# A change to a kernel

A Trainium2 kernel in raw Bass. Each change is traced through the code before it is run; then its result is given, and at the end why.

## The inputs

From the reference program:

~~~python
kernel_name = 'mk_gnn_ffn_d2_gnn_r8_3bb911'
~~~

The reference program's inputs, by name, type and shape:

~~~text
x: float32 [12500, 256]
src: int32 [212500]
dst: int32 [212500]
edge_weight: float32 [212500]
L0_gnn_W1: float32 [256, 64]
L0_gnn_b1: float32 [64]
L0_gnn_W2: float32 [64, 32]
L0_gnn_b2: float32 [32]
L0_gnn_Wd1: float32 [32, 64]
L0_gnn_bd1: float32 [64]
L0_gnn_Wd2: float32 [64, 256]
L0_gnn_bd2: float32 [256]
L0_ffn_sW1: float32 [256, 256]
L0_ffn_sb1: float32 [256]
L0_ffn_sW2: float32 [256, 128]
L0_ffn_sb2: float32 [128]
L0_ffn_sW3: float32 [128, 256]
L0_ffn_sb3: float32 [256]
L0_ffn_eW1: float32 [4, 256, 128]
L0_ffn_eb1: float32 [4, 128]
L0_ffn_eW2: float32 [4, 128, 64]
L0_ffn_eb2: float32 [4, 64]
L0_ffn_eW3: float32 [4, 64, 256]
L0_ffn_eb3: float32 [4, 256]
L0_ffn_gW: float32 [256, 4]
L0_ffn_gb: float32 [4]
L1_gnn_W: float32 [256, 256]
L1_gnn_attn_l: float32 [8, 32]
L1_gnn_attn_r: float32 [8, 32]
L1_ffn_attention_mask: float32 [8, 1, 1, 512]
L1_ffn_wr: float32 [256, 1]
L1_ffn_br: float32 [1]
L1_ffn_w1: float32 [256, 1024]
L1_ffn_b1: float32 [1024]
L1_ffn_w2: float32 [1024, 256]
L1_ffn_b2: float32 [256]
~~~

## The kernel

This version passes the check below. Parts that the changes do not touch are left out, as marked.

~~~python
import numpy as np
import concourse.bass as bass
from concourse import mybir
from contextlib import ExitStack
F32, BF16, I32 = mybir.dt.float32, mybir.dt.bfloat16, mybir.dt.int32
ALU, ACT, AX = mybir.AluOpType, mybir.ActivationFunctionType, mybir.AxisListType
P = 128
N, D = 12500, 256
E = 212500
TILES = -(-E // P)
TB = -(-TILES // P)
GW = 4
WIN = -(-N // P)
GROUPS = -(-WIN // GW)
W = GROUPS * GW
# ... lines 16 to 20 left out
QUAD = 4
# ... lines 22 to 37 left out
HEADS, HD = 8, 32
# ... lines 39 to 43 left out
RW = HEADS * (HD + 1) + HEADS
# ... lines 45 to 66 left out
class Phase:
# ... lines 68 to 78 left out
    def ps(self, name, shape, dt=F32):
        return self.stack.enter_context(self.nc.psum_tensor(f"{self.name}_{name}", shape, dt))
# ... lines 81 to 112 left out
def schedule(nc, K, src, dst, ew):
    G = GROUPS
    with Phase(nc, "sch") as ph:
# ... lines 116 to 122 left out
        earlier = ph.sb("earlier", [P, TB, G + 1], BF16)
# ... lines 124 to 143 left out
        rowx = ph.ps("rowx", [P, 4, 512])
        rowp = rowx[0:1, :, :]
        colp = ph.ps("colp", [P, 512])
        tp = [ph.ps(f"tp{i}", [P, 3 * P]) for i in range(3)]
# ... lines 148 to 338 left out
def first_table(nc, K, x, w1):
    LO, HI, CHUNK, BLK = 4, 32, 64, 4
    PARTS, SLOTS_X, CHUNKS, LAG, EARLY = 3, 4, 5, 2, 3
# ... lines 342 to 358 left out
    with Phase(nc, "t1") as ph:
# ... lines 360 to 366 left out
        ew3 = ph.sb("ew3", [P, SP, PARTS], BF16)
# ... lines 368 to 372 left out
        lo_ew = [ph.sb(f"lo_ew{i}", [P, CHUNK, PARTS, LO], BF16) for i in range(2)]
        spread = ph.sb("spread", [P, TOTAL, PARTS, LO])
# ... lines 375 to 378 left out
        pd = [ph.ps(f"pd{i}", [P, 512]) for i in range(2)]
        px = [ph.ps(f"px{i}", [P, 2, GW * P]) for i in range(2)]
        pm = [ph.ps(f"pm{i}", [P, GW, CH1]) for i in range(2)]
        pw = pm[0][:, :, :].rearrange("p w c -> p (w c)")[:, 0:W]
# ... lines 383 to 432 left out
        def _(dve):
# ... lines 434 to 450 left out
            def hots(u):
# ... lines 452 to 459 left out
                own.then(tt(lo_ew[h][:, :, :, :], lo_hot[h][:, :, :].unsqueeze(2).to_broadcast([P, CHUNK, PARTS, LO]),
                            ew3[:, at, :].unsqueeze(3).to_broadcast([P, CHUNK, PARTS, LO]), ALU.mult))
# ... lines 462 to 495 left out
            own.then(ts(deg[:, :], pw, 1.0, None, ALU.add))
# ... lines 497 to 507 left out
        def _(pe):
            def sums(u):
# ... lines 510 to 512 left out
                for half in range(2):
# ... lines 514 to 516 left out
                    for j in range(half_sets):
                        at = slice((half * half_sets + j) * n, (half * half_sets + j + 1) * n)
                        width = n * PARTS * LO
# ... lines 520 to 564 left out
            for i in range(SB):
                ins = nc.tensor.matmul(pw, partT[:, i // BLK, i % BLK, :, :].rearrange("p x l -> p (x l)"), woh[:, i, :],
# ... lines 567 to 569 left out
        def _(act):
# ... lines 571 to 575 left out
            def sums_kept(u):
                n = steps_in_set(u)
                half_sets = CHUNK // n // 2
                for half in range(2):
                    use, at = use_of(u, half), first_set(u) + half * half_sets
                    act.wait_ge(pd_done, use + 1)
                    sums = pd[use % 2][:, 0:half_sets * n * PARTS * LO].rearrange("q (j k a) -> q j k a", k=n,
                                                                                 a=PARTS * LO)
# ... lines 584 to 665 left out
def first_sum(nc, K, b1, w2):
    RING, C, PARTS, AHEAD = 4, CH1, 4, 3
# ... lines 668 to 672 left out
    assert SECTIONS % PARTS == 0 and QUADS % RING == 0
    with Phase(nc, "conv1") as ph:
        rows = ph.sb("rows", [P, SLOTS, C])
        hot = ph.sb("hot", [P, PARTS, SECT, P])
        stored = [ph.sem(f"stored{h}") for h in range(PARTS)]
# ... lines 678 to 684 left out
        pm = [ph.ps(f"pm{i}", [P, QUAD, C]) for i in range(RING)]
        pt, pv = ph.ps("pt", [CH1, GW * P]), ph.ps("pv", [P, GW, CH2])
# ... lines 687 to 695 left out
        def _(act):
            def sections(at, until):
                for section in range(at, until):
                    part, lap = section % PARTS, section // PARTS
                    if section >= PARTS:
                        act.wait_ge(stored[part], lap * 16)
                        act.wait_ge(mm_done, (section - PARTS + 1) * SECT)
# ... lines 703 to 729 left out
            for h in range(PARTS):
                act.wait_ge(stored[h], SECTIONS // PARTS * 16)
# ... lines 732 to 736 left out
        def _(sp):
            def keys(shift):
                return K.keyd[P + shift:P + shift + SP * P].rearrange("(b p e) -> p b e", p=P, e=P)
            segs = P // HEADS
            flag_stores = [(K.fld.rearrange("(b p) e -> p b e", p=P), flb[:, :, :]),
                           (K.thd[0, :].rearrange("(b p) -> p b", p=P), th[:, 0, :])]
            for i in range(segs):
                at = K.thd[1, :].rearrange("(b g s) -> s g b", g=HEADS, s=segs)[segs - 1 - i]
# ... lines 745 to 759 left out
        def _(dve):
# ... lines 761 to 772 left out
            def weigh(q):
                s = q * QUAD
                dve.wait_ge(arrived, q + 1)
                r = rows[:, s % SLOTS:s % SLOTS + QUAD, :]
                tt(r, r, K.ew[:, s:s + QUAD].unsqueeze(2).to_broadcast([P, QUAD, C]), ALU.mult).then_inc(weighted, 1)
            def sums(t, at, n):
                for i in range(at, at + n):
                    q, s = t * TURN_QUADS + i, t * (TURN_QUADS * QUAD) + i * QUAD
                    ws = quad_windows(dve, K, q)
                    if q + 1 < QUADS:
                        weigh(q + 1)
# ... lines 784 to 808 left out
            weigh(0)
# ... lines 810 to 822 left out
        def _(pe):
            def products(t, at, n):
                for i in range(at, at + n):
# ... lines 826 to 828 left out
                    for k in range(QUAD):
                        ins = nc.tensor.matmul(pm[i % RING][:, k, :], hot[:, q * QUAD // SECT % PARTS, (q * QUAD + k) % SECT, :],
# ... lines 831 to 852 left out
def nodes(nc, K, a):
    RING = QUAD
# ... lines 855 to 858 left out
    BANKS, PARTS = 3, 3
    G5 = NE + 1
    ROWS = PARTS * PARTS * G5
    WC, H1 = D + 2 * HEADS, HD + 1
    C = CH2
    with Phase(nc, "nod") as ph:
# ... lines 865 to 881 left out
        b3p = ph.sb("b3p", [G5, PARTS, D], BF16)
        place = ph.sb("place", [G5, PARTS, PARTS, PARTS, G5], BF16)
# ... lines 884 to 899 left out
        gp = ph.sb("gp", [P, GW, PARTS, PARTS, G5], BF16)
# ... lines 901 to 903 left out
        pw = ph.sb("pw", [P, 2, WC])
# ... lines 905 to 907 left out
        pm = [ph.ps(f"pm{i}", [P, QUAD, C]) for i in range(2)]
        px = ph.ps("px", [P, 2, GW * P])
        big = ph.ps("big", [P, GW, 512])
# ... lines 911 to 923 left out
        (ring_done, ring_kept, lg_done, shifted, exped, gated, exped2, weighed, g5_done, g5t_kept, gb_done, e2t_kept,
         out_done, f_done, f_kept, f_stored) = (
            ph.sem(x) for x in ("ring_done ring_kept lg_done shifted exped gated exped2 weighed g5_done g5t_kept "
# ... lines 927 to 933 left out
        def _(sp):
# ... lines 935 to 958 left out
            put(pw[:, :, 0:D], a["L1_gnn_W"].rearrange("(k p) c -> p k c", p=P))
# ... lines 960 to 974 left out
        def _(pe):
# ... lines 976 to 1022 left out
            def gates_turned(n):
                pe.wait_ge(weighed, n + 1)
# ... lines 1025 to 1053 left out
            def projected(n):
                pe.wait_ge(xt_kept, n * 2 + 2)
                for i in range(GW):
                    for k in range(2):
                        ins = mm(big[:, i, 0:WC], xt[:, k, i * P:(i + 1) * P], pw[:, k, :], start=(k == 0),
# ... lines 1059 to 1063 left out
            for j in range(PARTS):
                mm(po[0:ROWS, 0, :], at_row(j), b3p[:, j, :], start=(j == 0), stop=(j == PARTS - 1))
# ... lines 1066 to 1106 left out
        def _(act):
# ... lines 1108 to 1130 left out
            def segment(n, lap, j, more):
# ... lines 1132 to 1143 left out
                act.activation(ex[:, :, :], gt[:, :, :], ACT.Exp).then_inc(exped, 1)
                for m in range(L1):
                    rect(n, m, h1[:, m, :], sb1[:, m:m + 1] if m < 2 else eb1[:, m - 2:m - 1])
                    if m == 2:
                        act.wait_ge(gated, n + 1)
                        act.activation(ex[:, :, :], dif[:, :, :], ACT.Exp).then_inc(exped2, 1)
# ... lines 1150 to 1159 left out
                heads = ft[:, :, 0:HEADS * H1].rearrange("p w (h d) -> p w h d", d=H1)
                act.activation(heads[:, :, :, 0:HD], big[:, :, 0:D].rearrange("p w (h d) -> p w h d", d=HD), ACT.Copy)
                act.activation(K.a2[:, ds(g * GW, GW), :], big[:, :, D + HEADS:WC], ACT.Copy)
                act.activation(ft[:, :, HEADS * H1:RW], big[:, :, D:D + HEADS], ACT.Copy).then_inc(f_kept, 1)
# ... lines 1164 to 1170 left out
        def _(dve):
# ... lines 1172 to 1183 left out
            for j in range(PARTS):
                own.did(dve.tensor_copy(place[:, j, j, :, :],
                                        K.ident[0:G5, 0:G5].unsqueeze(1).to_broadcast([G5, PARTS, G5])))
# ... lines 1187 to 1190 left out
            own.then(dve.memset(ft[:, :, 0:HEADS * H1].rearrange("p w (h d) -> p w h d", d=H1)[:, :, :, HD], 1.0))
            dve.wait_ge(loaded, 16 * LOADS)
            for j in range(PARTS):
                own.then(dve.tensor_copy(b3p[:, j, :], b3[:, :]))
                if j < PARTS - 1:
                    own.then(tt(b3[:, :], b3[:, :], b3p[:, j, :], ALU.subtract))
            dve.sem_inc(parted, 1)
            for i in range(2):
                own.then(tt(pr[:, :, :], pw[:, :, 0:D], at[:, i, :].unsqueeze(1).to_broadcast([P, 2, D]), ALU.mult))
                own.then(dve.tensor_reduce(pw[:, :, D + i * HEADS:D + (i + 1) * HEADS],
# ... lines 1201 to 1204 left out
            def weigh(q):
                s = q * QUAD
                dve.wait_ge(arrived, q + 1)
                r = rows[:, s % SLOTS:s % SLOTS + QUAD, :]
                tt(r, r, K.ew[:, s:s + QUAD].unsqueeze(2).to_broadcast([P, QUAD, C]), ALU.mult
                   ).then_inc(row_weighted, 1)
            def add(q, at_, n):
                for i in range(n):
                    s = q * QUAD + i * QUAD
                    if q + i + 1 < QUADS:
                        weigh(q + i + 1)
# ... lines 1216 to 1243 left out
            def gates(n):
# ... lines 1245 to 1251 left out
                own.then(dve.tensor_reduce(sm[:, :], ex[:, :, :], AX.X, ALU.add))
                own.then(dve.reciprocal(sm[:, :], sm[:, :]))
                own.then(tt(gt[:, :, :], ex[:, :, :], over(sm[:, :]), ALU.mult))
                own.did(dve.tensor_reduce(mx[:, :], gt[:, :, :], AX.X, ALU.max))
                ge, gj = gt[:, :, :].unsqueeze(3).to_broadcast(X5), gt[:, :, :].unsqueeze(2).to_broadcast(X5)
                own.did(tt(gtx[:, :, :, :], gj, ge, ALU.is_gt))
                own.then(tt(eqx[:, :, :, :], gj, ge, ALU.is_equal))
                own.did(tt(dif[:, :, :], gt[:, :, :], over(mx[:, :]), ALU.subtract))
                own.then(tt(eqx[:, :, :, :], eqx[:, :, :, :], low[:, :, :].unsqueeze(1).to_broadcast(X5), ALU.mult))
                dve.sem_inc(gated, 1)
                own.then(tt(gtx[:, :, :, :], gtx[:, :, :, :], eqx[:, :, :, :], ALU.add))
                own.then(dve.tensor_reduce(rank[:, :, :], gtx[:, :, :, :], AX.X, ALU.add))
                dve.wait_ge(exped2, n + 1)
                own.then(dve.scalar_tensor_tensor(out=gt[:, :, :], in0=rank[:, :, :], scalar=1.5, in1=ex[:, :, :],
                                                  op0=ALU.is_lt, op1=ALU.mult))
                own.then(dve.tensor_reduce(sm[:, :], gt[:, :, :], AX.X, ALU.add))
                own.then(dve.reciprocal(sm[:, :], sm[:, :]))
                own.then(tt(g5[:, :, 0:NE], gt[:, :, :], over(sm[:, :]), ALU.mult))
                left = g5
                for k in range(PARTS):
                    own.then(dve.tensor_copy(gp[:, :, :, k, :],
                                             left[:, :, :].unsqueeze(2).to_broadcast([P, GW, PARTS, G5])))
                    if k < PARTS - 1:
                        own.then(tt(gr[:, :, :], left[:, :, :], gp[:, :, 0, k, :], ALU.subtract))
                        left = gr
                dve.sem_inc(weighed, 1)
            def gated_experts(n):
                for q in range(PAIRS):
                    dve.wait_ge(gb_done, n * PAIRS + q + 1)
                    dve.wait_ge(ring_kept, n * R + BANKS + L1 + 1 + q + 1)
                    tt(e2t[:, q, :], e2[:, q, :], px[:, q, :], ALU.mult).then_inc(e2t_kept, 1)
            GATES = 17 + 5
            PER = 2 * (1 + 2 * GW + 1) + GATES
            dve.sem_inc(added, QUAD)
            weigh(0)
            add(0, 0, FIRST[0])
            start = own.start()
            def segment(n, lap, j, more):
                q, at_ = lap * TURN_QUADS + FIRST[j], FIRST[j]
                own.turn(start, n, PER)
                done = 0
                def sums(m):
                    nonlocal done
                    m = min(m, more - done)
                    add(q + done, at_ + done, m)
                    done += m
                scale(n, q)
                sums(4)
                dve.wait_ge(sig_done, n + 1)
                dve.wait_ge(x_loaded, n * 16 + 16)
                own.then(tt(xg[:, :, :], xg[:, :, :], sg[:, :, :], ALU.add))
                statistics(n, 0)
                sums(1)
                inverses(n, 0)
                sums(2)
                columns(n, 0)
                sums(1)
                gates(n)
                sums(3)
                gated_experts(n)
                sums(1)
                dve.wait_ge(out_done, n + 1)
                own.then(tt(xg[:, :, :], xg[:, :, :], po, ALU.add))
                statistics(n, 1)
                sums(1)
                inverses(n, 1)
                sums(2)
                columns(n, 1)
                sums(more)
                assert own.k == PER, own.k
            turns(dve, segment)
def attention(nc, K, wr, br, out):
    SEGS, SECTS = P // HEADS, 6
    NB, NQ, SLOTS = STEPS // SEGS, SEGS // QUAD, SECTS * SECT
    PERIOD, PARTS, LONG, LEAD = 3, 3, 9, 5
    H1 = HD + 1
    SLOT = SEGS + 1
    WIDTH = HEADS * H1
    assert PERIOD * SEGS == SLOTS and SEGS == 2 * SECT and LONG % PERIOD == 0
    done_in = [-(-STEPS * (n + 1) // (GROUPS * SEGS)) - 1 for n in range(GROUPS)]
    group_at = {done + k: (n, k) for n, done in enumerate(done_in[:-1]) for k in range(1, 5)}
    assert len(group_at) == 4 * (GROUPS - 1) and max(group_at) < NB
    with Phase(nc, "att") as ph:
        sources = K.edges[:, 0, :].bitcast(I32)
        xv = ph.sb("xv", [P, GW, D])
        spare = K.edges[:, 1, :]
        xr = spare[:, 0:GW * RN].rearrange("p (w c) -> p w c", c=RN)
        low = xr[:, :, 0:D]
        wrt, brt = spare[:, GW * RN:GW * RN + D], ph.sb("brt", [P, 1])
        th = spare[0:1, GW * RN + D:GW * RN + D + 2 * HEADS * SLOT].rearrange("a (d h s) -> a d h s", d=2, h=HEADS)
        spare2 = K.a2[0:1, :, :].rearrange("a w h -> a (w h)")
        rv, ro = (spare2[:, i * 2 * HEADS * SLOT:(i + 1) * 2 * HEADS * SLOT].rearrange(
            "a (d h s) -> a d h s", d=2, h=HEADS) for i in range(2))
        rc = spare2[:, 4 * HEADS * SLOT:4 * HEADS * SLOT + 2 * P].rearrange("a (d s h) -> a d s h", d=2, h=HEADS)
        st, rs, rs1, nm = ph.sb("st", [P, GW, 8]), ph.sb("rs", [P, GW]), ph.sb("rs1", [P, GW]), ph.sb("nm", [P, GW])
        den, dots = ph.sb("den", [P, GW, HEADS]), ph.sb("dots", [P, GW])
        rows = ph.sb("rows", [P, SLOTS, RW])
        sel = ph.sb("sel", [P, SEGS, P])
        bc = ph.sb("bc", [P, SEGS, P], BF16)
        sel_t = ph.sb("sel_t", [P, SEGS, P], BF16)
        a2b = ph.sb("a2b", [P, W, PARTS, HEADS], BF16)
        other = ph.sb("other", [P, PERIOD])
        a1 = ph.sb("a1", [P, SEGS, HEADS])
        a2 = ph.sb("a2", [P, P])
        fl = ph.sb("fl", [P, P + 2], BF16)
        mx, my = ph.sb("mx", [P, P]), ph.sb("my", [P, P])
        cc = ph.sb("cc", [P, 2])
        uv = ph.sb("uv", [P, 2, P + HEADS])
# ... lines 1360 to 1372 stand in the diff
         x_turned, fl_loaded, th_loaded, local_done, row_done, row_kept, row_scanned, carry_kept, col_done, m_ready,
         m_turned, d_ready, p_ready, f_done, chain, passed, set_up, split, c_kept, a2_kept, weights_in, x_loaded,
         divided, low_ready, exped, settled, rooted, scaled, normed, based, weighted, base_stored, rows_stored,
         copied) = (
            ph.sem(x) for x in (
                "idx_ready taken weighed mm_done added bc_loaded apart t_ready o_ready a_done a1_ready "
                "x_turned fl_loaded th_loaded local_done row_done row_kept row_scanned carry_kept col_done m_ready "
                "m_turned d_ready p_ready f_done chain passed set_up split c_kept a2_kept weights_in x_loaded "
                "divided low_ready exped settled rooted scaled normed based weighted base_stored rows_stored "
                "copied").split())
        block = ph.block()
        def blocks(eng, body):
            for b in range(NB):
                body(b // LONG, b % LONG, b < NB - 1, b < NB - 2)
        block_of = lambda turn, i: turn * LONG + i
        slot = lambda i, s: i % PERIOD * SEGS + s
        @block.sync
        def _(sp):
            def places(n):
                sp.dma_start(bc[:, :, :].rearrange("p s e -> p (s e)"),
                             K.reld[ds(n * (SEGS * P), SEGS * P)].unsqueeze(0).to_broadcast([P, SEGS * P])
                             ).then_inc(bc_loaded, 16)
            def flags(n):
                sp.dma_start(fl[:, :], K.fld[ds(n * SEGS, SEGS), :].unsqueeze(1).to_broadcast([SEGS, HEADS, P + 2])
                             ).then_inc(fl_loaded, 16)
                for d in range(2):
                    sp.dma_start(th[0:1, d, :, 1:SLOT],
                                 K.thd[d:d + 1, ds(n * SEGS, SEGS)].unsqueeze(1).to_broadcast([1, HEADS, SEGS])
                                 ).then_inc(th_loaded, 16)
            def selections(n, q):
                sp.dma_start(sel[:, q * QUAD:(q + 1) * QUAD, :].rearrange("p i n -> p (i n)"),
                             K.seld[ds(n * NQ + q, 1)].rearrange("a p f -> p (a f)")).then_inc(sel_loaded[q], 16)
            sp.dma_start(wrt, wr.rearrange("c a -> a c").to_broadcast([P, D])).then_inc(weights_in, 16)
            sp.dma_start(brt[:, :], br.unsqueeze(0).to_broadcast([P, 1])).then_inc(weights_in, 16)
            places(0)
            for q in range(NQ):
                selections(0, q)
            sp.wait_ge(set_up, 1)
            flags(0)
            sp.wait_ge(t_ready, 1)
            places(1)
            sp.wait_ge(m_ready, 1)
            flags(1)
            sp.wait_ge(t_ready, 2)
            places(2)
            def body(b, more, most, further):
                if most:
                    sp.wait_ge(m_ready, b + 2)
                    flags(b + 2)
                for q in range(NQ):
                    if q == 2 and further:
                        sp.wait_ge(t_ready, b + 3)
                        places(b + 3)
                    if more:
                        sp.wait_ge(mm_done, b * SEGS + (q + 1) * QUAD)
                        selections(b + 1, q)
            for b in range(NB):
                body(b, b < NB - 1, b < NB - 2, b < NB - 3)
        @block.gpsimd
        def _(pool):
            pool.wait_ge(idx_ready, 1)
            for n in range(STEPS // SECT):
                pool.sem_inc(taken, 1)
                for k in range(n * SECT, (n + 1) * SECT):
                    if k >= SLOTS and k % SECT == 0:
                        pool.wait_ge(mm_done, k - SLOTS + SECT)
                    pool.indirect_dma_start(out=rows[:, k % SLOTS, :], out_offset=None, in_=K.ftd,
                                            in_offset=bass.IndirectOffsetOnAxis(ap=sources[:, k:k + 1], axis=0)
                                            ).then_inc(gathered[n % SECTS], 16)
        @block.scalar
        def _(act):
# ... lines 1444 to 1449 left out
            def exponentials(n):
                act.wait_ge(divided, n + 1)
                if n > 0:
                    act.wait_ge(rows_stored, n * 16)
                act.activation(low.rearrange("p w (h d) -> p w h d", d=HD),
                               K.acc[:, ds(group_of(act, K, n) * GW, GW), :, 0:HD], ACT.Relu, scale=-1.0
                               ).then_inc(low_ready, 1)
                act.wait_ge(low_ready, n + 1)
                act.activation(low, low, ACT.Exp, scale=-1.0).then_inc(exped, 1)
            def roots(n):
                act.wait_ge(settled, n + 1)
                act.activation(rs[:, :], st[:, :, 7], ACT.Sqrt, bias=K.eps[:, 0:1]).then_inc(rooted, 1)
            def normal_rows(n):
                act.wait_ge(scaled, n + 1)
                for i in range(GW):
                    ins = act.activation(xr[:, i, 0:D], xv[:, i, :], ACT.Identity, bias=nm[:, i:i + 1],
                                         scale=rs[:, i:i + 1])
                ins.then_inc(normed, 1)
                act.wait_ge(normed, n + 1)
                for i in range(GW):
                    ins = act.activation(xv[:, i, :], xv[:, i, :], ACT.Identity, bias=nm[:, i:i + 1],
                                         scale=rs1[:, i:i + 1])
                ins.then_inc(based, 1)
                act.wait_ge(based, n + 1)
                act.dma_start(by_window(K.xnd[group_rows(n), RN:RB]), xv[:, :, :]).then_inc(base_stored, 16)
            def finished(n):
                act.wait_ge(base_stored, n * 16 + 16)
                rows_ = ds(act.value_load(K.copied[0:1, n:n + 1], min_val=0, max_val=N - GW * P), GW * P)
                if n > 0:
                    act.wait_ge(copied, n * 16)
                act.dma_start(out[rows_, :], K.xnd[rows_, RN:RB]).then_inc(copied, 16)
                if n + 1 < GROUPS:
                    fetch(n + 1)
                act.wait_ge(weighted, n + 1)
                act.dma_start(by_window(K.xnd[group_rows(n), 0:RN]), xr[:, :, :]).then_inc(rows_stored, 16)
            PIECES = {1: exponentials, 2: roots, 3: normal_rows, 4: finished}
            def attention_of(turn, i):
                use, third = divmod(i, PERIOD)
                for k in range(2):
                    j = 2 * third + k
                    act.wait_ge(gathered[j], turn * (LONG // PERIOD * SECT * 16) + (use + 1) * SECT * 16)
                    ins = act.activation(a1[:, k * SECT:(k + 1) * SECT, :],
                                         rows[:, j * SECT:(j + 1) * SECT, HEADS * H1:RW], ACT.Copy)
                ins.then_inc(a1_ready, 1)
            def distances(n):
                act.wait_ge(bc_loaded, n * 16 + 16)
                act.activation(sel_t[:, :, :], bc[:, :, :], ACT.Abs, bias=K.ncol[:, 0:1]).then_inc(apart, 1)
            def columns(n, i):
                act.wait_ge(apart, n + 1)
                act.activation(sel_t[:, :, :], sel_t[:, :, :], ACT.Relu, bias=K.ones[:, 0:1], scale=-1.0
                               ).then_inc(t_ready, 1)
                act.wait_ge(t_ready, n + 1)
                act.activation(other[:, i % PERIOD:i % PERIOD + 1], sel_t[:, 0, 0:1], ACT.Copy, bias=1.0, scale=-1.0).then_inc(o_ready, 1)
            def ends(n):
                act.wait_ge(row_done, n + 1)
                for d in range(2):
                    ends_of = rv[0:1, d, :, 1:SLOT].rearrange("a h s -> a s h")
                    ins = act.activation(ends_of if d == 0 else ends_of[:, ::-1, :],
                                         pr[:, d, :].rearrange("a (s h) -> a s h", h=HEADS), ACT.Copy)
                ins.then_inc(row_kept, 1)
            def carries(n):
                act.wait_ge(row_scanned, n + 1)
                for d in range(2):
                    into = ro[0:1, d, :, 0:SEGS].rearrange("a h s -> a s h")
                    ins = act.activation(rc[:, d, :, :], into if d == 0 else into[:, ::-1, :], ACT.Copy)
                ins.then_inc(carry_kept, 1)
                act.activation(rv[0:1, 0, :, 0], ro[0:1, 0, :, SEGS], ACT.Copy)
            def crossing(n, first=False):
                act.wait_ge(col_done, n + 1)
                if not first:
                    act.wait_ge(m_ready, n)
                act.activation(cc[:, :], pc, ACT.Copy).then_inc(c_kept, 1)
            def weights(n):
                act.wait_ge(d_ready, n + 1)
                act.activation(pe_row[:, :], df[0:1, P:P + HEADS], ACT.Exp)
                if n >= 2:
                    act.wait_ge(weighed, (n - 1) * NQ)
                act.activation(pw[:, n % 2, :], df[:, 0:P], ACT.Exp).then_inc(p_ready, 1)
            act.activation(sources[:, 0:STEPS], K.edges[:, 0, 0:STEPS], ACT.Copy).then_inc(idx_ready, 1)
            fetch(0)
            distances(0)
            columns(0, 0)
            attention_of(0, 0)
            ends(0)
            carries(0)
            crossing(0, first=True)
            weights(0)
            act.wait_ge(a_done, 1)
            distances(1)
            columns(1, 1)
            attention_of(0, 1)
            ends(1)
            carries(1)
            crossing(1)
            def body(turn, i, more, most):
                b = block_of(turn, i)
                n, m = b + 1, b + 2
                if more:
                    weights(n)
                if most:
                    act.wait_ge(a_done, n + 1)
                    distances(m)
                if most:
                    columns(m, i + 2)
                    attention_of(turn, i + 2)
                    ends(m)
                    carries(m)
                    crossing(m)
                if b in group_at:
                    group, piece = group_at[b]
                    PIECES[piece](group)
            blocks(act, body)
            for piece in range(1, 5):
                PIECES[piece](GROUPS - 1)
            act.wait_ge(copied, GROUPS * 16)
            act.wait_ge(rows_stored, GROUPS * 16)
        @block.tensor
        def _(pe):
            mm, turn_ = nc.tensor.matmul, nc.tensor.transpose
            def heads_turned(n):
                pe.wait_ge(a1_ready, n + 1)
                turn_(px, a1[:, :, :].rearrange("p s h -> p (s h)"), K.ident[:, :]).then_inc(x_turned, 1)
            def own_places(n, q):
                at = [a2b[:, ds(w, 1), :, :].rearrange("p a c h -> p (a c h)")
                      for w in quad_windows(pe, K, n * NQ + q)]
                for a in at:
                    pe.lower_ap(a)
                return at
            def own_attention(n, at):
                pe.wait_ge(t_ready, n + 1)
                pe.wait_ge(a2_kept, n + 1)
                gate(pe, passed)
                for s in range(SEGS):
                    ins = mm(pa[:, s * PARTS * HEADS:(s + 1) * PARTS * HEADS], sel_t[:, s, :], at[s], start=True,
                             stop=True)
                ins.then_inc(a_done, 1)
            def ends_turned(n):
                pe.wait_ge(local_done, n + 1)
                mm(pr[:, 0, :], mx[:, P - 1:P], K.ident[:, :], start=True, stop=True)
                mm(pr[:, 1, :], mx[:, 0:1], K.ident[:, :], start=True, stop=True).then_inc(row_done, 1)
            def carries_turned(n):
                pe.wait_ge(carry_kept, n + 1)
                for d in range(2):
                    ins = mm(pc[:, d:d + 1], rc[0:1, d, :, :].rearrange("a s h -> a (s h)"), K.ones[0:1, 0:1],
                             start=True, stop=True)
                ins.then_inc(col_done, 1)
            def maxima_turned(n):
                pe.wait_ge(m_ready, n + 1)
                pe.wait_ge(a2_kept, n + 2)
                turn_(pmx, mx[:, :], K.ident[:, :]).then_inc(m_turned, 1)
            def factor(n):
                pe.wait_ge(p_ready, n + 1)
                mm(pf, sel[0:1, 0, :], pe_row[:, :], start=True, stop=True).then_inc(f_done, 1)
            def sums(b, i, q, k0=0, k1=QUAD):
                if k0 == 0:
                    pe.wait_ge(weighed, b * NQ + q + 1)
                    pe.wait_ge(sel_loaded[q], b * 16 + 16)
                for k in range(k0, k1):
                    s = q * QUAD + k
                    pe.wait_ge(added, b * SEGS + s + 1)
                    mm(pm[(b * SEGS + s) % LEAD][:, 0:WIDTH], sel[:, s, :], rows[:, slot(i, s), 0:WIDTH],
                       start=True, stop=True).then_inc(mm_done, 1)
            pe.wait_ge(split, 1)
            for n in range(2):
                heads_turned(n)
                ends_turned(n)
                own_attention(n, [a for q in range(NQ) for a in own_places(n, q)])
# ... lines 1617 to 1629 left out
                    maxima_turned(n)
                if most:
                    at += own_places(m, 0) + own_places(m, 1)
                sums(b, i, 1)
                if most:
                    at += own_places(m, 2)
                sums(b, i, 2)
                if most:
                    at += own_places(m, 3)
                    heads_turned(m)
                sums(b, i, 3, 0, 2)
                if most:
                    ends_turned(m)
                sums(b, i, 3, 2, QUAD)
                if most:
                    own_attention(m, at)
                    carries_turned(m)
            blocks(pe, body)
        @block.vector
        def _(dve):
            own = Own(dve, chain)
            tt, scan = dve.tensor_tensor, dve.tensor_tensor_scan
            own.did(dve.memset(th[:, :, :, :], NEG))
            own.then(dve.memset(uv[:, :, P:P + HEADS], 0.0))
            dve.sem_inc(added, LEAD)
            for c in range(PARTS):
                own.then(dve.tensor_copy(a2b[:, :, c, :], K.a2[:, :, :]))
                if c < PARTS - 1:
                    own.then(tt(K.a2[:, :, :], K.a2[:, :, :], a2b[:, :, c, :], ALU.subtract))
            own.then(dve.memset(rv[:, :, :, :], NEG))
            dve.sem_inc(set_up, 1)
            dve.sem_inc(split, 1)
            dve.sem_inc(a2_kept, 1)
            def local(n):
                dve.wait_ge(fl_loaded, n * 16 + 16)
                own.wait()
                dve.wait_ge(x_turned, n + 1)
                own.then(scan(my[:, :], fl[:, 0:P], px, NEG, ALU.add, ALU.max))
                scan(mx[:, ::-1], fl[:, P:0:-1], my[:, ::-1], NEG, ALU.add, ALU.max).then_inc(local_done, 1)
            def along(n):
                dve.wait_ge(th_loaded, n * 32 + 32)
                own.wait()
                dve.wait_ge(row_kept, n + 1)
                flat = lambda r: r[0:1, :, :, :].rearrange("a d h s -> a (d h s)")
                scan(flat(ro), flat(th), flat(rv), NEG, ALU.add, ALU.max).then_inc(row_scanned, 1)
            def joined(n):
                dve.wait_ge(a_done, n + 1)
                own.then(dve.tensor_reduce(a2[:, :].rearrange("p (s h) -> p s h", h=HEADS),
                                           pa.rearrange("p (s c h) -> p s h c", c=PARTS, h=HEADS), AX.X, ALU.add))
                dve.sem_inc(a2_kept, 1)
            def whole(n):
                dve.wait_ge(c_kept, n + 1)
                own.wait()
                own.then(scan(my[:, :], fl[:, 0:P], mx[:, :], cc[:, 0:1], ALU.add, ALU.max))
                scan(mx[:, ::-1], fl[:, P:0:-1], my[:, ::-1], cc[:, 1:2], ALU.add, ALU.max).then_inc(m_ready, 1)
            def exponents(n):
                dve.wait_ge(m_turned, n + 1)
                own.wait()
                flat = a1[:, :, :].rearrange("p s h -> p (s h)")
                first, e = slice(0, HEADS), slice(P, P + HEADS)
                own.did(tt(uv[0:1, 0, e], rc[0:1, 0, 0, :], pmx[0:1, first], ALU.min))
                own.did(tt(uv[:, 0, 0:P], flat, a2[:, :], ALU.add))
                own.did(tt(uv[:, 1, 0:P], pmx, a2[:, :], ALU.add))
                own.did(tt(uv[0:1, 1, e], pmx[0:1, first], a2[0:1, first], ALU.add))
                own.wait(back=3)
                own.then(tt(uv[0:1, 0, e], uv[0:1, 0, e], a2[0:1, first], ALU.add))
                own.then(dve.scalar_tensor_tensor(out=uv[:, :, :], in0=uv[:, :, :], scalar=0.2, in1=uv[:, :, :],
                                                  op0=ALU.mult, op1=ALU.max))
                tt(df[:, :], uv[:, 0, :], uv[:, 1, :], ALU.subtract).then_inc(d_ready, 1)
            def weigh(b, i, q):
                if q == 0:
                    dve.wait_ge(p_ready, b + 1)
                s0 = slot(i, q * QUAD)
                r = rows[:, s0:s0 + QUAD, 0:WIDTH].rearrange("p s (h d) -> p s h d", d=H1)
                p = pw[:, b % 2, q * QUAD * HEADS:(q + 1) * QUAD * HEADS].rearrange("p (s h) -> p s h", h=HEADS)
                tt(r, r, p.unsqueeze(3).to_broadcast([P, QUAD, HEADS, H1]), ALU.mult).then_inc(weighed, 1)
            flat_acc = K.acc[:, :, :, :].rearrange("p w h d -> p (w h d)")
            def places(b, q):
                ws = quad_windows(dve, K, b * NQ + q)
                at = [flat_acc[:, ds(w * WIDTH, WIDTH)] for w in ws]
                counts = [b * SEGS + q * QUAD + LEAD + k for k in range(QUAD)]
                for a in at:
                    dve.lower_ap(a)
                for c in counts:
                    dve.compute_val(c)
                return at, counts
            def rescale(b, i, where):
                at, order = where
                a = at[0].rearrange("p (h d) -> p h d", d=H1)
                dve.wait_ge(o_ready, b + 1)
                dve.wait_ge(f_done, b + 1)
                dve.wait_ge(added, order[0])
                own.then(dve.scalar_tensor_tensor(out=a, in0=pf.unsqueeze(2).to_broadcast([P, HEADS, H1]),
                                                  scalar=other[:, i % PERIOD:i % PERIOD + 1], in1=a, op0=ALU.add, op1=ALU.mult))
            def add(b, q, where, k0=0, k1=QUAD):
                at, order = where
                for k in range(k0, k1):
                    dve.wait_ge(added, order[k])
                    if k % 2 == 0:
                        dve.wait_ge(mm_done, order[k] - LEAD + 2)
                    tt(at[k], at[k], pm[(order[k] - LEAD) % LEAD][:, 0:WIDTH], ALU.add).then_inc(added, 1)
            def quotients(n):
                g = group_of(dve, K, n)
                a = K.acc[:, ds(g * GW, GW), :, :]
                dve.wait_ge(added, LEAD + min(done_in[n] + 1, NB) * SEGS)
                own.then(dve.tensor_scalar(den[:, :, :], a[:, :, :, HD], 0.5, None, ALU.max))
                own.then(dve.reciprocal(den[:, :, :], den[:, :, :]))
                tt(a[:, :, :, 0:HD], a[:, :, :, 0:HD],
                   den[:, :, :].unsqueeze(3).to_broadcast([P, GW, HEADS, HD]), ALU.mult).then_inc(divided, 1)
            def sums_of_rows(n):
                a = K.acc[:, ds(group_of(dve, K, n) * GW, GW), :, 0:HD]
                heads = lambda t: t.rearrange("p w (h d) -> p w h d", d=HD)
                dve.wait_ge(exped, n + 1)
                own.then(dve.scalar_tensor_tensor(out=a, in0=a, scalar=0.0, in1=heads(low), op0=ALU.max, op1=ALU.add))
                dve.wait_ge(x_loaded, n * 16 + 16)
                own.then(dve.scalar_tensor_tensor(out=heads(xv[:, :, :]), in0=a, scalar=-1.0, in1=heads(xv[:, :, :]),
                                                  op0=ALU.add, op1=ALU.add))
            def moments(n):
                for i in range(GW):
                    own.did(dve.bn_stats(st[:, i, 0:6], xv[:, i, :]))
                own.wait()
                for i in range(GW):
                    own.did(dve.bn_aggr(st[:, i, 6:8], st[:, i, 0:6]))
                own.wait()
                dve.sem_inc(settled, 1)
            def scales(n):
                dve.wait_ge(rooted, n + 1)
                own.then(dve.reciprocal(rs[:, :], rs[:, :]))
                own.did(dve.tensor_scalar(rs1[:, :], rs[:, :], 1.0, None, ALU.add))
                own.then(dve.scalar_tensor_tensor(out=nm[:, :], in0=st[:, :, 6], scalar=-1.0, in1=rs[:, :],
                                                  op0=ALU.mult, op1=ALU.mult))
                dve.sem_inc(scaled, 1)
            def row_weights(n):
                g = group_of(dve, K, n)
                dve.wait_ge(normed, n + 1)
                if n == 0:
                    dve.wait_ge(weights_in, 32)
                junk = flat_acc[:, ds(g * (GW * WIDTH), D)]
                for i in range(GW):
                    own.wait()
                    own.did(dve.scalar_tensor_tensor(out=junk, in0=xr[:, i, 0:D], scalar=1.0, in1=wrt,
                                                     op0=ALU.mult, op1=ALU.mult, accum_out=dots[:, i:i + 1]))
                own.wait()
                own.did(dve.tensor_scalar(K.wv[:, ds(g * GW, GW)], dots[:, :], brt[:, 0:1], None, ALU.add))
                own.then(dve.tensor_scalar(xr[:, :, D], dots[:, :], brt[:, 0:1], None, ALU.add))
                dve.sem_inc(weighted, 1)
            own.did(dve.memset(K.acc[:, :, :, :], 0.0))
            local(0)
            along(0)
            joined(0)
            whole(0)
            exponents(0)
            for q in range(NQ - 1):
                weigh(0, 0, q)
            local(1)
            along(1)
            joined(1)
            def body(turn, i, more, most):
                b = block_of(turn, i)
                n, m = b + 1, b + 2
                group, piece = group_at.get(b, (None, None))
                where = places(b, 0)
                if more:
                    whole(n)
                rescale(b, i, where)
                add(b, 0, where, 0, 2)
                if more:
                    exponents(n)
                weigh(b, i, 3)
                add(b, 0, where, 2, QUAD)
                where = places(b, 1)
                add(b, 1, where, 0, 2)
                if more:
                    weigh(n, i + 1, 0)
                add(b, 1, where, 2, QUAD)
                if piece == 1:
                    quotients(group)
                if piece == 3:
                    scales(group)
                if piece == 4:
                    row_weights(group)
                where = places(b, 2)
                add(b, 2, where, 0, 2)
                if most:
                    local(m)
                if more:
                    weigh(n, i + 1, 1)
                add(b, 2, where, 2, QUAD)
                where = places(b, 3)
                if most:
                    along(m)
                add(b, 3, where, 0, 2)
                if most:
                    joined(m)
                if more:
                    weigh(n, i + 1, 2)
                add(b, 3, where, 2, QUAD)
                if piece == 1:
                    sums_of_rows(group)
                if piece == 2:
                    moments(group)
            blocks(dve, body)
            quotients(GROUPS - 1)
            sums_of_rows(GROUPS - 1)
            moments(GROUPS - 1)
            scales(GROUPS - 1)
            row_weights(GROUPS - 1)
def choose(nc, K):
    BITS, STEP = 16, 2
    TRIED = (1 << STEP) - 1
    with Phase(nc, "top") as ph:
        kb, sg, half = (ph.sb(x, [P, W], I32) for x in ("kb", "sg", "half"))
        up, low = ph.sb("up", [P, W]), ph.sb("low", [P, W])
        hits = ph.sb("hits", [P, TRIED, W])
        hit, sure, tie, rank, ones = (ph.sb(x, [P, W]) for x in ("hit", "sure", "tie", "rank", "ones"))
        cur, step, left = (ph.sb(x, [P, 1]) for x in ("cur", "step", "left"))
        cand, cnt, over = (ph.sb(x, [P, TRIED]) for x in ("cand", "cnt", "over"))
        lower = ph.sb("lower", [P, P])
        place, part, tile = (ph.sb(x, [P, W], I32) for x in ("place", "part", "tile"))
        partf = ph.sb("partf", [P, W])
        partb, tileb = ph.sb("partb", [P, W], BF16), ph.sb("tileb", [P, W], BF16)
        in_tile = ph.sb("in_tile", [P, W, PICKED], BF16)
        named = ph.sb("named", [P, W, 2, PICKED], BF16)
        in_part = ph.sb("in_part", [P, W, P], BF16)
        rowf = ph.sb("rowf", [P, PICKED])
        ptot, ptie = ph.ps("ptot", [P, TRIED]), ph.ps("ptie", [P, 2, W])
        prow = ph.ps("prow", [P, 2, PICKED])
        chain, counted, total, lower_ready, parts_ready, rows_named = (
            ph.sem(x) for x in ("chain", "counted", "total", "lower_ready", "parts_ready", "rows_named"))
        block = ph.block()
        COUNTS = 2 * (BITS // STEP) + 2
        QUARTER = W // 4
        @block.gpsimd
        def _(pool):
            pool.memset(lower[:, :], 1.0).then_inc(lower_ready, 1)
            pool.wait_ge(lower_ready, 1)
            pool.affine_select(out=lower[:, :], in_=lower[:, :], compare_op=ALU.is_gt, fill=0.0, base=0,
                               pattern=[[1, P]], channel_multiplier=-1).then_inc(lower_ready, 1)
        @block.tensor
        def _(pe):
            for r in range(COUNTS):
                pe.wait_ge(counted, r + 1)
                nc.tensor.matmul(ptot[:, :], K.ones[:, :], cnt[:, :], start=True, stop=True).then_inc(total, 1)
# ... lines 1873 to 1967 left out
def feed_forward(nc, K, w1, b1, w2, b2, out):
    M = HID // P
    RING = 4
# ... lines 1971 to 1973 left out
    with Phase(nc, "ffn") as ph:
# ... lines 1975 to 1981 left out
        ring = [ph.ps(f"ring{i}", [P, GW * P]) for i in range(RING)]
        px = ph.ps("px", [P, 2, GW * P])
        py = ph.ps("py", [P, GW, D])
# ... lines 1985 to 2073 left out
def build(nc, a, out, until=None, dump=None):
    K = Kept()
    with ExitStack() as stack:
# ... lines 2077 to 2081 left out
        K.etd = dram("edge_tiles", [TB * P, 3 * P])
        K.keyd = dram("keys", [P + SP * P + P])
        K.t1 = dram("table1", [NP, CH1])
        K.t2 = dram("table2", [NP, CH2])
        K.xd = dram("x_spilled", [NP, D])
        K.xnd = dram("x_normal", [NP, RB])
        K.ftd = dram("ft_rows", [NP, RW])
        K.fld = dram("flags", [SP, P + 2], BF16)
        K.thd = dram("crossings", [2, SP])
        K.seld = dram("selections", [STEPS // QUAD, P, QUAD * P])
        K.reld = dram("places", [SP * P], BF16)
        K.ident, K.ones, K.iota = sb("ident", [P, P]), sb("ones", [P, P]), sb("iota", [P, P])
        K.onesb, K.iotab = sb("onesb", [P, P], BF16), sb("iotab", [P, P], BF16)
        K.eps = sb("eps", [P, 1])
        K.real, K.ncol = sb("real", [P, W]), sb("ncol", [P, 1])
        K.iotaw = K.iota[:, 0:W]
        K.edges = sb("edges", [P, 2, SP])
        K.wpack = sb("wpack", [1, SP // QUAD], I32)
        K.wcol, K.order = sb("wcol", [P, SB]), sb("order", [1, GROUPS], I32)
        K.copied = sb("copied", [1, GROUPS], I32)
        K.dis = sb("dis", [P, W])
        K.a2 = sb("a2", [P, W, HEADS])
        K.moments = sb("moments", [P, 4 * W])
        K.mv = K.moments[:, 0:2 * W].rearrange("p (w c) -> p w c", c=2)
        K.rs, K.nmr = K.moments[:, 2 * W:3 * W], K.moments[:, 3 * W:4 * W]
# ... lines 2107 to 2119 left out
        K.wv, K.picked = sb("wv", [P, W]), sb("picked", [P, PICKED], I32)
        with nc.sbuf_tensor("sums", [P, W, HEADS, HD + 1], F32) as acc:
# ... lines 2122 to 2135 left out
~~~

## The check

Each version is built for the chip and then run in the instruction-level simulator with its race detector on. The run must end, and the outputs must be finite and agree with the reference within bounds. A version can fail by a data race, a semaphore race, a deadlock, NaN or inf, wrong values, a read of memory that it has not written, or a refusal by the build. The simulator fills memory that was never written with NaN and refuses most reads of bytes that still belong to an earlier tile. The race detector takes semaphore waits and drains, with what follows from them, as order. Queue order serves between TensorE's matmuls and transposes, except in the row-tile case below; on another engine it does not order a compute instruction's write after an earlier compute instruction's read, whatever the distance. It also counts as data races, when nothing orders them, two engines on one PSUM bank and 32-partition quadrant, reads included; two matmuls from different row tiles of one tiling mode into one bank and quadrant; and two Pool instructions in which different Q7 cores both read or both write the same 16 partitions, the cores being counted from each operand's start partition. A wait on an engine's compute instruction covers its earlier compute instructions. Most reads of SBUF or PSUM bytes last written under another tensor's name are refused, padding included.

## Change 1, to the kernel above

~~~diff
--- before.py
+++ after.py
@@ -1360,13 +1360,13 @@
         df = ph.sb("df", [P, P + HEADS])
         pe_row = ph.sb("pe_row", [1, HEADS])
         pm = [ph.ps(f"pm{i}", [P, 512]) for i in range(LEAD)]
-        pw = K.moments[:, 0:2 * P].rearrange("p (h c) -> p h c", h=2)
         pxr = ph.ps("pxr", [P, 3, P])
         px, pr = pxr[:, 0, :], pxr[0:1, 1:3, :]
         pma = ph.ps("pma", [P, 4, P])
         pmx, pa = pma[:, 0, :], pma[:, 1:4, :].rearrange("p a b -> p (a b)")
-        pcf = ph.ps("pcf", [P, 2 + HEADS])
+        pcf = ph.ps("pcf", [P, 2 + HEADS + 2 * P])
         pc, pf = pcf[:, 0:2], pcf[:, 2:2 + HEADS]
+        pw = pcf[:, 2 + HEADS:2 + HEADS + 2 * P].rearrange("p (h c) -> p h c", h=2)
         sel_loaded = [ph.sem(f"sel_loaded{q}") for q in range(NQ)]
         gathered = [ph.sem(f"gathered{k}") for k in range(SECTS)]
         (idx_ready, taken, weighed, mm_done, added, bc_loaded, apart, t_ready, o_ready, a_done, a1_ready,
~~~

### Trace

1. Single hunk, in order.
- The line making `pw` a view of SBUF `K.moments[:, 0:2 * P]` is removed.
- `pcf` grows from `[P, 2 + HEADS]` to `[P, 2 + HEADS + 2 * P]`, from 10 to 266 fp32.
- `pw` becomes columns 10 to 265 of `pcf`, shaped [128, 2, 128].
- Users of `pw` are `weights` on ScalarE and `weigh` on VectorE. Other users of `pcf` are `pc` (PE writes, ScalarE reads) and `pf` (PE writes, VectorE reads). No semaphore is altered.

2. Does PSUM still hold the phase? Five `pm` tensors take 2048 B each, `pxr` 3*128*4 = 1536 B, `pma` 2048 B, `pcf` 266*4 = 1064 B. Each fits a 2 KiB bank, which makes 5+1+1+1 = 8 banks. The count matches the old one, so space is settled.

3. Are the new operands legal? `act.activation(pw[:, n % 2, :], df[:, 0:P], ACT.Exp)` writes fp32 to PSUM from ScalarE, a 4-byte dtype. `weigh` is `tt(r, r, p...)` with `r` in SBUF and `p` in PSUM, so only one PSUM input. The view of 2*128 columns splits evenly. `factor` and `carries_turned` use `start=True`; that clears has_written bits over the bank, not data, and every such group is one matmul. The pw bytes therefore survive. Legality and values hold.

4. Are pw bytes written before being read? `weights(0)` writes half 0 and increments `p_ready` to 1. `weigh(0, 0, 0)` waits `p_ready >= 1`. The reuse guard for n >= 2, `act.wait_ge(weighed, (n - 1) * NQ)`, with NQ = 16/4 = 4, gives 4 for n = 2, so half 0 is rewritten after all four quads of block 0. Byte overlap is closed by that wait.

5. The bank is another matter. The Trainium skill's PSUM page says that different engines touching one bank and 32-partition quadrant together collide, even at disjoint columns. Both halves of `pw`, plus `pc` and `pf`, now share one bank over all four quadrants. The double buffering by `n % 2` separates bytes but not banks.

6. ScalarE write against VectorE read, first trip b = 0. VectorE runs `rescale(0)`, `add(0, 0, where, 0, 2)`, `exponents(1)`, then `weigh(0, 0, 3)`. `exponents(1)` ends with `.then_inc(d_ready, 1)`, bringing `d_ready` to 2. ScalarE in body 0 calls `weights(1)`: `act.wait_ge(d_ready, n + 1)` is met at 2. The `n >= 2` guard is skipped, and the Exp writes `pw[:, 1, :]`. On VectorE `weigh(0, 0, 3)` comes next; with q = 3 it does not even wait on `p_ready`, and reads `pw[:, 0, 96:128]`. Does anything order these two? The `d_ready` increment precedes `weigh(0, 0, 3)`, so ScalarE does not wait for it. VectorE next waits on `p_ready >= 2` only in `weigh(1, 1, 0)`, after the read in question. Neither direction is closed: same bank, same quadrants, one write and one read.

7. Middle trip b = 5. `weights(6)` waits `d_ready >= 7` and `weighed >= 20`. Blocks 0 to 4 give 20, so `weigh(5, 5, 3)`, which is number 24, is not covered. `exponents(6)` again precedes it. Same open pair. In the last block `more` is false, so no `weights` follows; the pair stops at b = NB-2.

8. PE write against VectorE read. `factor(0)` waits only `p_ready >= 1` and writes `pf` over 128 partitions, since `sel[0:1, 0, :]` supplies 128 columns. `weigh(0, 0, 0)` waits on the same count. Its call site lies in the left-out lines 1617 to 1629, so its exact position is not used for the finding.
`carries_turned(m)` is printed: for m = 2 it waits `carry_kept >= 3` and writes `pc`. `carry_kept` follows `along(2)` through `row_scanned`. VectorE then proceeds to `joined(2)` and `weigh(1, 1, 2)`, which reads `pw`. `joined(2)` waits `a_done >= 3`, issued by PE just before `carries_turned(2)`, so it does not cover that matmul. A second open pair.

9. Did the old location avoid this? With `pw` in SBUF, the two halves were separate bytes and the step-6 pair shared nothing. The remaining `pcf` accesses were PE writes, the ScalarE `pc` read and the VectorE `pf` read. The move is what adds the conflicts.

10. Could a deadlock or bad value come first? No wait was changed, so progress is as before. The phase builds by steps 2 and 3, and the values follow the byte order of step 4. The unordered bank accesses arise in block 0 and depend on no rare schedule, since a race detector judges ordering. Forecast: a data race in the form of a PSUM bank conflict, first among `weights` or the PE matmuls against `weigh`.

Verdict before the run: it fails with a data race (chance of passing: 3 in 100).

### Result

The version failed with a data race.

~~~text
PsumBankConflict: PSUM bank conflict (core 0): Activation WRITE(att_pcf) and the earlier DVE READ(att_pcf) both use PSUM bank 7, partitions 0-31, and nothing orders them: the earlier instruction is DVE instruction #6270 and engine Activation is only synchronized with DVE instructions through #6269.
Prior Instruction I-122262 : DVE TensorTensor out=[dt.float32@att_rows_set+3264:[[13056, 128], [272, 4], [1, 264]]] in=[dt.float32@att_rows_set+3264:[[13056, 128], [272, 4], [1, 264]], dt.float32@att_pcf_set+106:[[266, 128], [1, 32], [0, 33]]] op=AluOpType.mult  update:S[att_weighed]++1
Current Instruction I-91107 : ACT Activation out=[dt.float32@att_pcf_set+138:[[266, 128], [1, 128]]] in=[dt.float32@att_df_set:[[136, 128], [1, 128]], 0, 1, 0] func=ActivationFunctionType.Exp  update:S[att_p_ready]++1
~~~

## Trying a fix

Step 6 found it: column 106 is half 0, quad 3, read by `weigh(0, 0, 3)` (#6270); column 138 starts half 1, written by `weights(1)`, synchronized only through #6269. Step 8's PE pairs in bank 7 need a separate bank; weights and reads need order.

~~~diff
--- before.py
+++ after.py
@@ -1324,5 +1324,5 @@
     SEGS, SECTS = P // HEADS, 6
     NB, NQ, SLOTS = STEPS // SEGS, SEGS // QUAD, SECTS * SECT
-    PERIOD, PARTS, LONG, LEAD = 3, 3, 9, 5
+    PERIOD, PARTS, LONG, LEAD = 3, 3, 9, 4
     H1 = HD + 1
     SLOT = SEGS + 1
@@ -1365,7 +1365,7 @@
         pma = ph.ps("pma", [P, 4, P])
         pmx, pa = pma[:, 0, :], pma[:, 1:4, :].rearrange("p a b -> p (a b)")
-        pcf = ph.ps("pcf", [P, 2 + HEADS + 2 * P])
+        pcf = ph.ps("pcf", [P, 2 + HEADS])
         pc, pf = pcf[:, 0:2], pcf[:, 2:2 + HEADS]
-        pw = pcf[:, 2 + HEADS:2 + HEADS + 2 * P].rearrange("p (h c) -> p h c", h=2)
+        pw = ph.ps("pw", [P, 2, P])
         sel_loaded = [ph.sem(f"sel_loaded{q}") for q in range(NQ)]
         gathered = [ph.sem(f"gathered{k}") for k in range(SECTS)]
@@ -1523,6 +1523,6 @@
                 act.wait_ge(d_ready, n + 1)
                 act.activation(pe_row[:, :], df[0:1, P:P + HEADS], ACT.Exp)
-                if n >= 2:
-                    act.wait_ge(weighed, (n - 1) * NQ)
+                if n > 0:
+                    act.wait_ge(weighed, n * NQ)
                 act.activation(pw[:, n % 2, :], df[:, 0:P], ACT.Exp).then_inc(p_ready, 1)
             act.activation(sources[:, 0:STEPS], K.edges[:, 0, 0:STEPS], ACT.Copy).then_inc(idx_ready, 1)
~~~

`LEAD` 4 frees a bank: 4+1+1+1+1 = 8. PE then never shares the bank of `pw`. `weights(n)` waits for `weighed >= n * NQ`, supplied by `weigh(b, i, 3)` directly after `exponents(n)`, so no cycle; later reads follow `p_ready`. The shorter ring waits for one more add; every printed turn has enough adds, `joined(m)` having 14 against 12 needed. The left-out place of `factor` and any hidden use of `LEAD` remain the risk. Chance of passing: 88 in 100.

The patched version passed the check.

The run confirms that four `pm` banks, a separate bank for `pw` and the wait `n * NQ` pass together; no hunk was tested alone, and the patched version was not run on a chip. The patch cures the fault. The rule asks that the PE pairs be ordered or kept in separate banks; the separate bank was the way taken here, not a need. The patch gives up `pw` inside `pcf`, one slot of the `pm` ring, and the overlap of the write of `pw` in `weights(n)` with `weigh(b, i, 3)`; the Exp into `pe_row` still comes before the wait. The second half of `pw` no longer buys any overlap. That the read belongs to block 0 is likely; the message names no block.

## Why change 1 failed

The deciding rule is in the check and in the Trainium skill's PSUM page: two engines on one bank and quadrant need ordering, whatever the columns. Before the change the halves were separate SBUF bytes, so `act.wait_ge(weighed, (n - 1) * NQ)` had only to protect the half being rewritten.

A chip would be harmed if the accesses overlap in time: that page reports an error status and mostly wrong data for the colliding read, while a write that collides only with a read landed intact. The version was not run there.

The trace in hindsight. The forecast was right. Step 6 decided it, and step 7 recounts correctly why later blocks have the same open pair. Step 8 leaves `factor(0)` aside because its call site is left out. Its second pair, `carries_turned(2)` against `weigh(1, 1, 2)`, follows from printed lines, but no run shows it. The patched version lacks it, because `pw` no longer shares the bank of `pc`. The result settles that disjoint columns do not excuse the `pw` pair.

To carry over. When a double buffer moves from SBUF into one PSUM bank, check that every access to either half is ordered against every access that another engine makes to the same bank and quadrant, reads against reads included. Here the guard that protects only the reused bytes stops one block short: it leaves out the reads of block n - 1.
